# A change to a kernel

A Trainium2 kernel in Tile for eight cores. Each change is traced through the code before it is run; then its result is given, and at the end why.

## The inputs

From the reference program:

~~~python
kernel_name = 'mk_seq_preln_d1_jaxref_r4_531247'
_drawn_inputs = setup_float32
def setup_float32(seed: int=0):
    np.random.seed(seed)
    _w = jnp.asarray
    def _L0_attn_setup():
        import jax, jax.numpy as jnp
        import numpy as np
        D_MODEL = 256
        NHEAD = 16
        HEAD_DIM = D_MODEL // NHEAD
        key = jax.random.key(0)
        ks = jax.random.split(key, 5)
        s = 1.0 / np.sqrt(D_MODEL)
        x = jax.random.normal(ks[0], (4, 512, D_MODEL), dtype=jnp.float32)
        W_qkv = jax.random.uniform(ks[1], (D_MODEL, 3 * D_MODEL), jnp.float32, -s, s)
        b_qkv = jax.random.uniform(ks[2], (3 * D_MODEL,), jnp.float32, -s, s)
        W_out = jax.random.uniform(ks[3], (D_MODEL, D_MODEL), jnp.float32, -s, s)
        b_out = jax.random.uniform(ks[4], (D_MODEL,), jnp.float32, -s, s)
        return {'x': x, 'W_qkv': W_qkv, 'b_qkv': b_qkv, 'W_out': W_out, 'b_out': b_out}
    _L0_attn_in = _L0_attn_setup()
    def _L0_ffn_setup():
        import jax, jax.numpy as jnp
        import numpy as np
        B, L, D, H, E, TOP_K = (4, 512, 256, 1024, 8, 2)
        LN_EPS = 1e-05
        key = jax.random.key(0)
        ks = jax.random.split(key, 8)
        x = jax.random.normal(ks[0], (B, L, D), dtype=jnp.float32)
        gate_w = jax.random.normal(ks[1], (D, E), dtype=jnp.float32) / np.sqrt(D)
        w1 = jax.random.normal(ks[2], (E, D, H), dtype=jnp.float32) / np.sqrt(D)
        b1 = jnp.zeros((E, H), dtype=jnp.float32)
        w2 = jax.random.normal(ks[3], (E, H, D), dtype=jnp.float32) / np.sqrt(H)
        b2 = jnp.zeros((E, D), dtype=jnp.float32)
        gamma = jnp.ones((D,), dtype=jnp.float32)
        beta = jnp.zeros((D,), dtype=jnp.float32)
        return {'x': x, 'gate_w': gate_w, 'w1': w1, 'b1': b1, 'w2': w2, 'b2': b2, 'gamma': gamma, 'beta': beta}
    _L0_ffn_in = _L0_ffn_setup()
    _d = {'L0_attn_x': _L0_attn_in['x'], 'L0_attn_W_qkv': _L0_attn_in['W_qkv'], 'L0_attn_b_qkv': _L0_attn_in['b_qkv'], 'L0_attn_W_out': _L0_attn_in['W_out'], 'L0_attn_b_out': _L0_attn_in['b_out'], 'L0_ffn_gate_w': _L0_ffn_in['gate_w'], 'L0_ffn_w1': _L0_ffn_in['w1'], 'L0_ffn_b1': _L0_ffn_in['b1'], 'L0_ffn_w2': _L0_ffn_in['w2'], 'L0_ffn_b2': _L0_ffn_in['b2'], 'L0_ffn_gamma': _L0_ffn_in['gamma'], 'L0_ffn_beta': _L0_ffn_in['beta']}
    _x0 = _d['L0_attn_x']
    _d['L0_attn_x'] = jax.random.normal(jax.random.fold_in(jax.random.key(0), 1), (8, 512, 256), dtype=_x0.dtype)
    del _x0
    return _d
def setup_float32(seed=0):
    import zlib
    import numpy as np
    out = dict(_drawn_inputs(seed))
    spreads = {'L0_ffn_b1': (0.0, 0.314),
     'L0_ffn_b2': (0.0, 0.1),
     'L0_ffn_gamma': (1.0, 0.2),
     'L0_ffn_beta': (0.0, 0.1)}
    factors = {}
    for name, (base, spread) in spreads.items():
        noise = np.random.default_rng([zlib.crc32(name.encode()), seed]).standard_normal(out[name].shape)
        drawn = base * np.exp(spread * noise) if base else spread * noise
        out[name] = jnp.asarray(drawn.astype(out[name].dtype))
    for name, factor in factors.items():
        out[name] = (out[name] * factor).astype(out[name].dtype)
    return out
def setup_inputs():
    return {k: jnp.asarray(v).astype(jnp.bfloat16) for k, v in setup_float32(0).items()}
~~~

## The kernel

This version passes the check below.

~~~python
import numpy as np
import ml_dtypes
from concourse import mybir
from concourse.libnrt import CoreAddress, get_dma_mask_from_physical
from concourse.replica_groups import logical_to_physical_core_id
F32 = mybir.dt.float32
BF16 = mybir.dt.bfloat16
U32 = mybir.dt.uint32
ALU = mybir.AluOpType
ACTF = mybir.ActivationFunctionType
ENG = mybir.EngineType
CAP = 112
EPS = 1e-5
def input_shard_spec():
    return {"L0_attn_x": (("core_a", "core_b", "hbm"), None, None)}
def _consts():
    i = np.arange(128)
    ident = np.eye(128)
    cmask = (i[None, :] >= i[:, None]).astype(np.float64)
    tri = (i[:, None] <= i[None, :]).astype(np.float64)
    ones = np.ones((128, 128))
    iota1 = np.tile(np.arange(1, CAP + 1)[None], (128, 1))
    b = np.concatenate([ident, cmask, tri, ones, iota1], 1).astype(ml_dtypes.bfloat16)
    par = (i // 16) % 2
    f = np.concatenate(
        [np.tile(np.arange(8)[None], (128, 1)), (1 - par)[:, None], par[:, None], -0.5 * np.ones((128, 4))], 1
    ).astype(np.float32)
    return b, f
def kernel(tc, ins, outs):
    nc = tc.nc
    V, S, G, T, SY = nc.vector, nc.scalar, nc.gpsimd, nc.tensor, nc.sync
    x_d = ins["L0_attn_x"]
    wqkv_d, bqkv_d = ins["L0_attn_W_qkv"], ins["L0_attn_b_qkv"]
    wout_d, bout_d = ins["L0_attn_W_out"], ins["L0_attn_b_out"]
    gw_d, w1_d, b1_d = ins["L0_ffn_gate_w"], ins["L0_ffn_w1"], ins["L0_ffn_b1"]
    w2_d, b2_d = ins["L0_ffn_w2"], ins["L0_ffn_b2"]
    ga_d, be_d = ins["L0_ffn_gamma"], ins["L0_ffn_beta"]
    out = outs[0]
    cb_np, cf_np = _consts()
    cb_d = nc.inline_tensor(cb_np, name="cb_table")
    cf_d = nc.inline_tensor(cf_np, name="cf_table")
    with (
        tc.sbuf_pool(name="cst", bufs=1) as cp,
        tc.sbuf_pool(name="wk", bufs=2) as wp,
        tc.sbuf_pool(name="pt", bufs=6) as ptp,
        tc.psum_pool(name="ps2", bufs=2) as ps2,
        tc.psum_pool(name="ps1", bufs=2) as ps1,
        tc.psum_pool(name="psa", bufs=2) as psa,
    ):
        def big():
            return ps2.tile([128, 2, 512], F32, tag="big", name="big")
        def small(shape, dt=F32):
            return ps1.tile(shape, dt, tag="small", name="small")
        def accp(shape):
            return psa.tile(shape, F32, tag="acc", name="acc")
        x_sb = cp.tile([128, 4, 256], BF16, name="x_sb")
        cb = cp.tile([128, cb_np.shape[1]], BF16, name="cb")
        cf = cp.tile([128, cf_np.shape[1]], F32, name="cf")
        wqkv = cp.tile([128, 2, 768], BF16, name="wqkv")
        rows = cp.tile([128, 128], BF16, name="rows")
        brow = cp.tile([128, 768], BF16, name="brow")
        warm = cp.tile([128, 512], BF16, name="warm")
        epsc = cp.tile([128, 1], F32, name="epsc")
        V.memset(warm[:], 0.0)
        V.memset(epsc[:], EPS)
        V.memset(rows[:], 0.0)
        V.memset(brow[:], 0.0)
        xr = x_d[0].rearrange("(t p) d -> p t d", p=128)
        SY.dma_start(out=x_sb[:, 0, :], in_=xr[:, 0, :])
        S.dma_start(out=x_sb[:, 1, :], in_=xr[:, 1, :])
        S.dma_start(out=cb[:], in_=cb_d[:, :])
        SY.dma_start(out=wqkv[:], in_=wqkv_d[:, :].rearrange("(k p) n -> p k n", p=128))
        SY.dma_start(out=x_sb[:, 2:4, :], in_=xr[:, 2:4, :])
        SY.dma_start(out=cf[:], in_=cf_d[:, :])
        SY.dma_start(out=brow[0:1, :], in_=bqkv_d[None, :])
        bo = cp.tile([128, 256], BF16, name="bo")
        SY.dma_start(out=bo[:], in_=bout_d[None, :].to_broadcast([128, 256]))
        SY.dma_start(out=rows[0:64, :], in_=b1_d[:, :].rearrange("e (m p) -> (e m) p", p=128))
        SY.dma_start(out=rows[64:66, :], in_=ga_d[:].rearrange("(k p) -> k p", p=128))
        SY.dma_start(out=rows[66:68, :], in_=be_d[:].rearrange("(k p) -> k p", p=128))
        wout = cp.tile([128, 2, 256], BF16, name="wout")
        SY.dma_start(out=wout[:], in_=wout_d[:, :].rearrange("(k p) n -> p k n", p=128))
        gw = cp.tile([128, 2, 8], BF16, name="gw")
        SY.dma_start(out=gw[:], in_=gw_d[:, :].rearrange("(k p) n -> p k n", p=128))
        b2p = cp.tile([128, 256], BF16, name="b2p")
        G.memset(b2p[:], 0.0)
        SY.dma_start(out=b2p[0:8, :], in_=b2_d[:, :])
        w1s = [cp.tile([128, 2, 1024], BF16, name=f"w1s{e}") for e in range(8)]
        w2s = [cp.tile([128, 8, 256], BF16, name=f"w2s{e}") for e in range(8)]
        for e in range(8):
            SY.dma_start(out=w1s[e][:], in_=w1_d[e].rearrange("(k p) n -> p k n", p=128))
            SY.dma_start(out=w2s[e][:], in_=w2_d[e].rearrange("(k p) n -> p k n", p=128))
        ident, cmask, tri, ones = (cb[:, i * 128:(i + 1) * 128] for i in range(4))
        iota1 = cb[:, 512:512 + CAP]
        iota8 = cf[:, 0:8]
        pare, paro = cf[:, 8:9], cf[:, 9:10]
        mhalf = cf[:, 10:14]
        Wp = cp.tile([128, 4, 128], BF16, name="Wp")
        G.memset(Wp[:], 0.0)
        vA = cp.tile([128, 4, 16, 17], BF16, name="vA")
        G.memset(vA[:, :, :, 16:17], 1.0)
        mv = cp.tile([128, 4, 2], F32, name="mv")
        xn = cp.tile([128, 4, 256], BF16, name="xn")
        xnT = [cp.tile([128, 2, 256], BF16, name=f"xnT{h}") for h in range(2)]
        qT = [[cp.tile([128, 256], BF16, name=f"qT{j}{h}") for h in range(2)] for j in range(2)]
        kT = [[[cp.tile([128, 256], BF16, name=f"kT{j}{p}{h}") for h in range(2)] for p in range(2)] for j in range(2)]
        cols = cp.tile([128, 68], F32, name="cols")
        O = [cp.tile([128, 2, 256], BF16, name=f"O{h}") for h in range(2)]
        x1 = [cp.tile([128, 2, 256], F32, name=f"x1{h}") for h in range(2)]
        mine = [cp.tile([128, 2, 256], BF16, name=f"mine{h}") for h in range(2)]
        xres = [cp.tile([128, 2, 256], F32, name=f"xres{h}") for h in range(2)]
        gwg = cp.tile([128, 2, 2, 8], BF16, name="gwg")
        bebc = cp.tile([128, 2, 128], BF16, name="bebc")
        b1f = cols[:, 0:64]
        gabf = cols[:, 64:68]
        lnt = {}
        sd2 = cp.tile([128, 1], F32, name="sd2")
        def ln_bn(half, i):
            if i == 0:
                lnt["st", half] = wp.tile([128, 2, 6], F32, name="st")
            V.bn_stats(lnt["st", half][:, i, :], x_sb[:, 2 * half + i, :])
        def ln_stats(half):
            t0 = 2 * half
            rs = wp.tile([128, 2], F32, name="rs")
            for i in range(2):
                V.bn_aggr(mv[:, t0 + i, :], lnt["st", half][:, i, :])
            if half == 0:
                sd = wp.tile([128, 2], F32, name="sd")
                S.activation(sd[:], mv[:, t0:t0 + 2, 1], ACTF.Sqrt, bias=epsc[:])
                S.activation(sd2[:], epsc[:], ACTF.Exp)
                V.reciprocal(rs[:], sd[:])
            else:
                ve = wp.tile([128, 2], F32, name="ve")
                V.tensor_scalar_add(ve[:], mv[:, t0:t0 + 2, 1], EPS)
                G.tensor_tensor(rs[:], ve[:], mhalf[:, 0:2], op=ALU.pow)
            lnt[half] = rs
        def ln_apply(half):
            for i in range(2):
                t = 2 * half + i
                V.tensor_scalar(
                    xn[:, t, :], x_sb[:, t, :], mv[:, t, 0:1], lnt[half][:, i:i + 1], ALU.subtract, ALU.mult
                )
        def ln_transpose(half):
            for i in range(2):
                tp = small([128, 2, 128], BF16)
                for k in range(2):
                    T.transpose(tp[:, k, :], xn[:, 2 * half + i, k * 128:(k + 1) * 128], ident)
                if half == 0 and i == 0:
                    S.copy(xnT[half][:, :, i * 128:(i + 1) * 128], tp[:])
                else:
                    V.tensor_copy(xnT[half][:, :, i * 128:(i + 1) * 128], tp[:])
        def colconst():
            pc = small([128, 128], BF16)
            T.transpose(pc[:], rows[:], ident)
            V.tensor_copy(cols[:], pc[:, 0:68])
        def laterconst():
            g32 = wp.tile([128, 2, 8], F32, name="g32")
            gwf = wp.tile([128, 2, 8], F32, name="gwf")
            G.tensor_copy(gwf[:], gw[:])
            G.tensor_tensor(g32[:], gwf[:], gabf[:, 0:2, None].to_broadcast([128, 2, 8]), op=ALU.mult)
            G.tensor_copy(gwg[:, 0], g32[:])
            G.tensor_tensor(gwg[:, 1], g32[:], gwg[:, 0], op=ALU.subtract)
            G.tensor_copy(bebc[:], gabf[:, 2:4, None].to_broadcast([128, 2, 128]))
        def residual(h):
            for i in range(2):
                G.tensor_tensor(xres[h][:, i, :], x_sb[:, 2 * h + i, :], bo[:], op=ALU.add)
        def proj(dst, half, c0):
            for k in range(2):
                T.matmul(
                    dst, wqkv[:, k, c0:c0 + 128], xnT[half][:, k, :], start=k == 0, stop=False, skip_group_check=True
                )
            for i in range(2):
                T.matmul(
                    dst[:, i * 128:(i + 1) * 128], brow[:, c0:c0 + 128], ones, start=False, stop=i == 1,
                    skip_group_check=True,
                )
        def qk_mm(half, j):
            if (half, j) == (0, 1):
                pk, pq = accp([128, 256])[:], accp([128, 256])[:]
            else:
                pk, pq = small([128, 256])[:], small([128, 256])[:]
            proj(pk, half, 256 + j * 128)
            proj(pq, half, j * 128)
            lnt["pk", half, j], lnt["pq", half, j] = pk, pq
        def k_evac(half, j, p, on_act=False):
            src, s = lnt["pk", half, j], (pare, paro)[p]
            if on_act:
                S.activation(kT[j][p][half][:], src, ACTF.Copy, scale=s)
            else:
                V.tensor_scalar(kT[j][p][half][:], src, s, None, ALU.mult)
        def q_evac(half, j, on_act=False):
            (S.copy if on_act else V.tensor_copy)(qT[j][half][:], lnt["pq", half, j])
        def v_proj(half, i):
            t = 2 * half + i
            pv = small([128, 256])
            T.matmul(pv[:], ones, brow[:, 512:768], start=True, stop=False)
            for k in range(2):
                T.matmul(
                    pv[:], xnT[half][:, k, i * 128:(i + 1) * 128], wqkv[:, k, 512:768], start=False, stop=k == 1
                )
            V.tensor_copy(vA[:, t, :, 0:16], pv[:].rearrange("p (h d) -> p h d", d=16))
        def qk(dst, h, kt, half, q0, q1):
            j, hh = divmod(h, 8)
            r0 = 32 * (hh // 2)
            ks = kT[j][hh % 2][kt // 2]
            T.matmul(
                dst, ks[r0:r0 + 32, (kt % 2) * 128:(kt % 2 + 1) * 128], qT[j][half][r0:r0 + 32, q0:q1], start=True, stop=True,
                skip_group_check=True,
            )
        PAIRS = [(g, hs) for g in range(2) for hs in ((0, 2), (4, 6), (1, 3), (5, 7))]
        UNITS = [(0, 1, p) for p in range(8)] + [(1, ty, p) for p in range(8) for ty in range(2)]
        pts, pos = {}, {}
        def qkexp(u):
            half, diag, p = UNITS[u]
            g, hs = PAIRS[p]
            sp = big()
            kt0 = 2 * half if diag else 0
            ncol = 384 if diag else 512
            for i, hh in enumerate(hs):
                qk(sp[:, i, 0:256], g * 8 + hh, kt0, half, 0, 256)
            for i, hh in enumerate(hs):
                if diag:
                    qk(sp[:, i, 256:384], g * 8 + hh, kt0 + 1, half, 128, 256)
                else:
                    qk(sp[:, i, 256:512], g * 8 + hh, kt0 + 1, half, 0, 256)
            pt = ptp.tile([128, 2, 4, 128], BF16, tag="pt", name="pt")
            S.activation(
                pt[:].rearrange("p h b c -> p h (b c)")[:, :, 0:ncol], sp[:, :, 0:ncol], ACTF.Exp, scale=0.25
            )
            pts[u] = pt
        def mask(u):
            half, diag, p = UNITS[u]
            if diag:
                dv = pts[u][:, :, 0:3:2, :]
                (G if p % 2 != half else V).tensor_tensor(
                    dv, dv, cmask[:, None, None, :].to_broadcast([128, 2, 2, 128]), op=ALU.mult
                )
        def poview(half, g):
            return pos[half, g][:, 0:272].rearrange("p (t h d) -> p t h d", t=2, d=17)
        def keep(u):
            half, diag, p = UNITS[u]
            T.matmul(
                pos[half, PAIRS[p][0]][:, 272:512], warm[:, 0:128], warm[:, 0:240], start=False, stop=False,
                skip_group_check=True,
            )
        def pv(u):
            half, diag, p = UNITS[u]
            g, hs = PAIRS[p]
            first = p % 4 == 0 and diag == 1 - half
            if (half == 0 or diag == 0) and p % 4 == 0:
                pos[half, g] = accp([128, 512])
            po, pt = poview(half, g), pts.pop(u)
            kt0 = 2 * half if diag else 0
            for i, hh in enumerate(hs):
                if diag:
                    work = ((0, kt0, 0), (1, kt0, 1), (1, kt0 + 1, 2))
                else:
                    work = ((0, 0, 0), (1, 0, 1), (0, 1, 2), (1, 1, 3))
                for n, (qt, kt, b) in enumerate(work):
                    last = p % 4 == 3 and diag and i == 1 and n == 2
                    T.matmul(
                        po[:, qt, hh, :], pt[:, i, b], vA[:, kt, g * 8 + hh, :], start=first and i == 0 and n == 0,
                        stop=bool(last), skip_group_check=True,
                    )
        def norm(half, g):
            po = poview(half, g)
            rc = wp.tile([128, 2, 8], F32, name="rc")
            V.reciprocal(rc[:], po[:, :, :, 16])
            V.tensor_tensor(
                O[half][:, :, g * 128:(g + 1) * 128].rearrange("p t (h d) -> p t h d", d=16), po[:, :, :, 0:16],
                rc[:, :, :, None].to_broadcast([128, 2, 8, 16]), op=ALU.mult,
            )
        state = {}
        def middle(half):
            t0 = 2 * half
            mv2 = wp.tile([128, 2, 2], F32, name="mv2")
            oTs = []
            for i in range(2):
                tp = small([128, 2, 128], BF16)
                for g in range(2):
                    T.transpose(tp[:, g, :], O[half][:, i, g * 128:(g + 1) * 128], ident)
                oT = wp.tile([128, 2, 128], BF16, name="oT")
                V.tensor_copy(oT[:], tp[:])
                oTs.append(oT)
            yield
            for i in range(2):
                pp = small([128, 256])
                for g in range(2):
                    T.matmul(pp[:], oTs[i][:, g, :], wout[:, g, :], start=g == 0, stop=g == 1)
                V.tensor_tensor(x1[half][:, i, :], pp[:], xres[half][:, i, :], op=ALU.add)
                s2 = wp.tile([128, 6], F32, name="s2")
                V.bn_stats(s2[:], x1[half][:, i, :])
                V.bn_aggr(mv2[:, i, :], s2[:])
            va = wp.tile([128, 2, 2], F32, name="va")
            V.tensor_scalar(va[:, 1, :], mv2[:, :, 1], 1.0 + EPS, EPS * EPS, ALU.mult, ALU.add)
            V.tensor_scalar_add(va[:, 0, :], mv2[:, :, 1], EPS)
            r = wp.tile([128, 2, 2], F32, name="r")
            G.tensor_tensor(r[:, 1, :], va[:, 1, :], mhalf[:, 0:2], op=ALU.pow)
            G.tensor_tensor(r[:, 0, :], va[:, 0, :], mhalf[:, 0:2], op=ALU.pow)
            r2b = wp.tile([128, 2, 256], BF16, name="r2b")
            for i in range(2):
                V.tensor_scalar(r2b[:, i, :], x1[half][:, i, :], mv2[:, i, 0:1], r[:, 1, i:i + 1], ALU.subtract, ALU.mult)
            yield
            tp = small([128, 2, 256], BF16)
            for i in range(2):
                for k in range(2):
                    T.transpose(tp[:, k, i * 128:(i + 1) * 128], r2b[:, i, k * 128:(k + 1) * 128], ident)
            r2T = wp.tile([128, 2, 256], BF16, name="r2T")
            V.tensor_copy(r2T[:], tp[:])
            yield
            pl = small([128, 2, 8])
            for i in range(2):
                for k in range(2):
                    T.matmul(pl[:, i, :], bebc[:, k, :], gw[:, k, :], start=k == 0, stop=False, skip_group_check=True)
                for k in range(2):
                    for s in range(2):
                        T.matmul(
                            pl[:, i, :], r2T[:, k, i * 128:(i + 1) * 128], gwg[:, s, k, :], start=False,
                            stop=k == 1 and s == 1, skip_group_check=True,
                        )
            lg = wp.tile([128, 2, 8], F32, name="lg")
            V.tensor_copy(lg[:], pl[:])
            mx = wp.tile([128, 2, 8], F32, name="mx")
            ix = wp.tile([128, 2, 8], U32, name="ix")
            for i in range(2):
                V.max(mx[:, i, :], lg[:, i, :])
            for i in range(2):
                V.max_index(ix[:, i, :], mx[:, i, :], lg[:, i, :])
            ixf = wp.tile([128, 2, 2], F32, name="ixf")
            V.tensor_copy(ixf[:], ix[:, :, 0:2])
            M = wp.tile([128, 2, 2, 8], F32, name="M")
            for i in range(2):
                V.tensor_tensor(
                    M[:, i, :, :], iota8[:, None, :].to_broadcast([128, 2, 8]),
                    ixf[:, i, :, None].to_broadcast([128, 2, 8]), op=ALU.is_equal,
                )
            mk = wp.tile([128, 2, 8], BF16, name="mk")
            V.tensor_tensor(mk[:], M[:, :, 0, :], M[:, :, 1, :], op=ALU.add)
            dl = wp.tile([128, 2], F32, name="dl")
            V.tensor_tensor(dl[:], mx[:, :, 0], mx[:, :, 1], op=ALU.subtract)
            th = wp.tile([128, 2], F32, name="th")
            S.activation(th[:], dl[:], ACTF.Tanh, scale=0.5)
            yield
            pm = small([128, 2, 8])
            T.matmul(pm[:, 0, :], tri, mk[:, 0, :], start=True, stop=True, skip_group_check=True)
            T.matmul(pm[:, 1, :], ones, mk[:, 0, :], start=True, stop=False, skip_group_check=True)
            T.matmul(pm[:, 1, :], tri, mk[:, 1, :], start=False, stop=True, skip_group_check=True)
            ps = wp.tile([128, 2, 8], BF16, name="ps")
            V.tensor_tensor(ps[:], pm[:], mk[:], op=ALU.mult)
            sel = [[wp.tile([128, 4, CAP], BF16, name=f"sel{i}{q}") for q in range(2)] for i in range(2)]
            for q in range(2):
                for i in range(2):
                    V.tensor_tensor(
                        sel[i][q][:], iota1[:, None, :].to_broadcast([128, 4, CAP]),
                        ps[:, i, q * 4:(q + 1) * 4, None].to_broadcast([128, 4, CAP]), op=ALU.is_equal,
                    )
            yield
            XT = [wp.tile([128, 2, 4, CAP], BF16, name=f"XT{q}") for q in range(2)]
            for q in range(2):
                for k in range(2):
                    px = small([128, 4, CAP])
                    for i in range(2):
                        T.matmul(px[:], r2b[:, i, k * 128:(k + 1) * 128], sel[i][q][:], start=i == 0, stop=i == 1)
                    if k == 1 and q == 1:
                        S.activation(
                            XT[q][:, k], px[:], ACTF.Identity, scale=gabf[:, k:k + 1], bias=gabf[:, 2 + k:3 + k]
                        )
                    else:
                        V.tensor_scalar(
                            XT[q][:, k], px[:], gabf[:, k:k + 1], gabf[:, 2 + k:3 + k], ALU.mult, ALU.add
                        )
                if q == 0:
                    yield
            ww = wp.tile([128, 2, 2], F32, name="ww")
            V.tensor_scalar(ww[:, :, 0], th[:], 0.5, 0.5, ALU.mult, ALU.add)
            V.tensor_scalar(ww[:, :, 1], th[:], -0.5, 0.5, ALU.mult, ALU.add)
            wt = wp.tile([128, 2, 2, 8], F32, name="wt")
            V.tensor_tensor(wt[:], M[:], ww[:, :, :, None].to_broadcast([128, 2, 2, 8]), op=ALU.mult)
            V.tensor_tensor(Wp[:, t0:t0 + 2, 0:8], wt[:, :, 0, :], wt[:, :, 1, :], op=ALU.add)
            swT = [wp.tile([128, 2, 256], BF16, name=f"swT{e2}") for e2 in range(4)]
            state[half] = dict(XT=XT, swT=swT, sel=sel, r=r, mv2=mv2)
            yield
        def post_dispatch(half):
            st_ = state[half]
            sel, r, mv2 = st_["sel"], st_["r"], st_["mv2"]
            t0 = 2 * half
            selw = [[wp.tile([128, 4, CAP], BF16, name=f"selw{i}{q}") for q in range(2)] for i in range(2)]
            for q in range(2):
                for i in range(2):
                    G.tensor_tensor(
                        selw[i][q][:], sel[i][q][:],
                        Wp[:, t0 + i, q * 4:(q + 1) * 4, None].to_broadcast([128, 4, CAP]), op=ALU.mult,
                    )
            base = wp.tile([128, 2, 256], F32, name="base")
            ab = wp.tile([128, 2, 2], F32, name="ab")
            G.tensor_scalar(ab[:, 0, :], r[:, 0, :], 1.0, 1.0, ALU.mult, ALU.add)
            G.tensor_tensor(ab[:, 1, :], r[:, 0, :], mv2[:, :, 0], op=ALU.mult)
            G.tensor_scalar(ab[:, 1, :], ab[:, 1, :], -1.0, 0.0, ALU.mult, ALU.add)
            for i in range(2):
                G.tensor_scalar(base[:, i, :], x1[half][:, i, :], ab[:, 0, i:i + 1], ab[:, 1, i:i + 1], ALU.mult, ALU.add)
            st_["selw"], st_["base"] = selw, base
            pw = small([128, 2, 128], BF16)
            for i in range(2):
                T.transpose(pw[:, i, :], Wp[:, t0 + i, :], ident)
            WT = wp.tile([128, 2, 128], BF16, name="WT")
            V.tensor_copy(WT[:], pw[:])
            st_["WT"] = WT
            yield
            for e2 in range(4):
                pst = small([128, 2, 256], BF16)
                for f in range(2):
                    e = e2 * 2 + f
                    for i in range(2):
                        T.transpose(pst[0:CAP, f, i * 128:(i + 1) * 128], st_["selw"][i][e // 4][:, e % 4, :], ident)
                V.tensor_copy(st_["swT"][e2][0:CAP], pst[0:CAP])
                yield
        hts, ys = {}, {}
        def ffn1(half, e):
            ph = big()
            hT = wp.tile([128, 8, CAP], BF16, name="hT", bufs=3)
            XT = state[half]["XT"][e // 4]
            for m in range(8):
                dst = ph[:, m // 4, (m % 4) * CAP:(m % 4 + 1) * CAP]
                for k in range(2):
                    T.matmul(
                        dst, w1s[e][:, k, m * 128:(m + 1) * 128], XT[:, k, e % 4, :], start=k == 0, stop=k == 1,
                        skip_group_check=True,
                    )
            for m in range(8):
                src = ph[:, m // 4, (m % 4) * CAP:(m % 4 + 1) * CAP]
                S.activation(hT[:, m, :], src, ACTF.Gelu, bias=b1f[:, e * 8 + m:e * 8 + m + 1])
            hts[half, e] = hT
        def ffn2(half, e):
            hT = hts.pop((half, e))
            py = small([128, 256])
            for m in range(8):
                T.matmul(py[0:CAP, :], hT[:, m, :], w2s[e][:, m, :], start=m == 0, stop=m == 7)
            y = wp.tile([128, 256], BF16, name="y", bufs=3)
            V.tensor_copy(y[0:CAP, :], py[0:CAP, :])
            ys[half, e] = y
        def comb(half, e):
            st_ = state[half]
            if e == 0:
                st_["acc"] = accp([128, 2, 256])
                for i in range(2):
                    T.matmul(st_["acc"][:, i, :], st_["WT"][:, i, :], b2p[:], start=i == 0, stop=False, skip_group_check=True)
            acc, y = st_["acc"], ys.pop((half, e))
            for i in range(2):
                T.matmul(
                    acc[:, i, :], st_["swT"][e // 2][0:CAP, e % 2, i * 128:(i + 1) * 128], y[0:CAP, :], start=False,
                    stop=e == 7, skip_group_check=True,
                )
            if e == 7:
                V.tensor_tensor(mine[half][:], acc[:], st_["base"][:], op=ALU.add)
        gath = [cp.tile([128, 7, 512], BF16, name=f"gath{h}") for h in range(2)]
        def exchange(cc, h):
            src = mine[h][:].rearrange("p t d -> p (t d)")
            for arm in tc.SwitchCoreId([ENG.Pool, ENG.SP, ENG.Activation], n=128):
                rank = arm.logical % 8
                here = int(arm) % 128
                root = arm.logical - rank
                if rank == 0:
                    cc.wait_entry_barrier(synchronizes=[])
                    slots = {}
                    for r in range(1, 8):
                        m = get_dma_mask_from_physical(logical_to_physical_core_id(root + r, arm.node_id_4), here)
                        q = 0 if h == 0 else r
                        slots.setdefault(q, []).append((r, bin(m).count("1")))
                    SY.dma_start(out=outv(0, h), in_=mine[h][:])
                    for q, lst in slots.items():
                        cc.wait_inc(cc.sems[q], sum(c for _, c in lst), acquire=[gath[h][:, r - 1, :] for r, _ in lst])
                    for r in range(1, 8):
                        (SY, S)[r % 2].dma_start(
                            out=outv(r, h), in_=gath[h][:, r - 1, :].rearrange("p (t d) -> p t d", t=2)
                        )
                else:
                    there = logical_to_physical_core_id(root, arm.node_id_4)
                    to = CoreAddress.from_physical(there)
                    cc.remote_dma(
                        gath[h][:, rank - 1, :], src, remote_sem=cc.sems[0 if h == 0 else rank], pid=to.pnc,
                        routing_id=to.rid, dma_engine_mask=get_dma_mask_from_physical(here, there),
                    )
        def outv(r, h):
            return out[r, h * 256:(h + 1) * 256, :].rearrange("(t p) d -> p t d", p=128)
        def step(gen, n=1):
            for _ in range(n):
                next(gen, None)
        with tc.manual_schedule(engines={ENG.PE, ENG.Activation, ENG.DVE, ENG.Pool}):
            S.activation(sd2[:], epsc[:], ACTF.Sqrt)
            pwm = small([128, 512])
            for _ in range(9):
                T.matmul(pwm[:], warm[:, 0:128], warm[:], start=True, stop=True)
            ln_bn(0, 0)
            ln_bn(0, 1)
            ln_stats(0)
            ln_apply(0)
            ln_bn(1, 0)
            ln_transpose(0)
            ln_bn(1, 1)
            ln_stats(1)
            qk_mm(0, 0)
            k_evac(0, 0, 0)
            q_evac(0, 0, on_act=True)
            k_evac(0, 0, 1)
            mA, mB = middle(0), middle(1)
            pA, pB = post_dispatch(0), post_dispatch(1)
            def aux(sl):
                if sl == 1:
                    qk_mm(0, 1)
                    k_evac(0, 1, 0)
                    q_evac(0, 1, on_act=True)
                    v_proj(0, 0)
                    v_proj(0, 1)
                elif sl == 2:
                    ln_apply(1)
                elif sl == 3:
                    k_evac(0, 1, 1)
                elif sl == 4:
                    ln_transpose(1)
                elif sl == 5:
                    qk_mm(1, 0)
                    k_evac(1, 0, 0)
                    q_evac(1, 0)
                elif sl == 6:
                    v_proj(1, 0)
                    norm(0, 0)
                elif sl == 7:
                    k_evac(1, 0, 1)
                    v_proj(1, 1)
                    residual(0)
                elif sl == 8:
                    qk_mm(1, 1)
                    k_evac(1, 1, 0)
                    q_evac(1, 1)
                elif sl == 9:
                    k_evac(1, 1, 1)
                    colconst()
                    laterconst()
                elif sl == 10:
                    norm(0, 1)
                elif sl == 11:
                    step(mA)
                elif sl == 12:
                    step(mA)
                elif sl == 16:
                    step(mA)
                elif sl == 17:
                    step(mA)
                elif sl == 18:
                    norm(1, 0)
                    residual(1)
                elif sl == 19:
                    step(mA)
                elif sl == 22:
                    step(mA)
                elif sl == 23:
                    step(mA)
            LAG = 3
            BUSY = (12, 22, 23)
            PVS = {4: (0,), 5: (1, 2), 6: (3,), 8: (4,), 9: (5, 6), 10: (7,)}
            for sl in range(24 + LAG):
                if sl < 24:
                    qkexp(sl)
                if 1 <= sl <= 24:
                    mask(sl - 1)
                for u in PVS.get(sl, (sl - LAG,) if sl > 10 else ()):
                    pv(u)
                if sl > 10 and sl not in BUSY:
                    keep(sl - LAG)
                aux(sl)
            norm(1, 1)
            ffn1(0, 0)
            step(mB)
            ffn1(0, 1)
            step(pA)
            order = [(h, e) for h in range(2) for e in range(8)]
            cc_cm = tc.collective(replica_groups=[list(range(8))], shared_outs=[g[:] for g in gath], sems=8)
            cc = cc_cm.__enter__()
            for n in range(16 + 1):
                if n + 2 < 16:
                    h, e = order[n + 2]
                    if (h, e) == (1, 0):
                        step(mB, 10)
                        step(pB, 1)
                    ffn1(h, e)
                if n < 16:
                    ffn2(*order[n])
                if n >= 1:
                    comb(*order[n - 1])
                if n < 4:
                    step(pA)
                if n < 5:
                    step(mB)
                if 7 <= n < 11:
                    step(pB)
                if n == 12:
                    exchange(cc, 0)
            exchange(cc, 1)
            cc_cm.__exit__(None, None, None)
~~~

## The check

Each version is built for the chip and then run in the instruction-level simulator with its race detector on. The run must end, and the outputs must be finite and agree with the reference within bounds. A version can fail by a data race, a semaphore race, a deadlock, NaN or inf, wrong values, a read of memory that it has not written, or a refusal by the build. The simulator fills memory that was never written with NaN and refuses most reads of bytes that still belong to an earlier tile. Tile gives a tile its slot at its first write; tiles of one tag take their slots in the order in which the code first writes them, while other ready work may be reordered; a deadlock over slots is found when the kernel is built.

## Change 1, to the kernel above

~~~diff
--- before.py
+++ after.py
@@ -9,8 +9,10 @@
 ALU = mybir.AluOpType
 ACTF = mybir.ActivationFunctionType
 ENG = mybir.EngineType
+AXX = mybir.AxisListType.X
 CAP = 112
 EPS = 1e-5
+SUM_LO, SUM_HI = 1e-26, 1e26
 def input_shard_spec():
     return {"L0_attn_x": (("core_a", "core_b", "hbm"), None, None)}
 def _consts():
@@ -39,6 +41,8 @@
     cb_np, cf_np = _consts()
     cb_d = nc.inline_tensor(cb_np, name="cb_table")
     cf_d = nc.inline_tensor(cf_np, name="cf_table")
+    big_np = np.where(np.arange(128)[None, :] <= np.arange(128)[:, None], 3e38, -3e38).astype(np.float32)
+    big_d = nc.inline_tensor(big_np, name="big_table")
     with (
         tc.sbuf_pool(name="cst", bufs=1) as cp,
         tc.sbuf_pool(name="wk", bufs=2) as wp,
@@ -114,6 +118,8 @@
         b1f = cols[:, 0:64]
         gabf = cols[:, 64:68]
         lnt = {}
+        rcall = cp.tile([128, 4, 16], F32, name="rcall")
+        cnt = cp.tile([128, 2], F32, name="cnt")
         sd2 = cp.tile([128, 1], F32, name="sd2")
         def ln_bn(half, i):
             if i == 0:
@@ -264,14 +270,23 @@
                     )
         def norm(half, g):
             po = poview(half, g)
-            rc = wp.tile([128, 2, 8], F32, name="rc")
-            V.reciprocal(rc[:], po[:, :, :, 16])
+            rc = rcall[:, half * 2 + g, :].rearrange("p (t h) -> p t h", t=2)
+            V.reciprocal(rc, po[:, :, :, 16])
             V.tensor_tensor(
                 O[half][:, :, g * 128:(g + 1) * 128].rearrange("p t (h d) -> p t h d", d=16), po[:, :, :, 0:16],
                 rc[:, :, :, None].to_broadcast([128, 2, 8, 16]), op=ALU.mult,
             )
         state = {}
-        def middle(half):
+        wpf = cp.tile([128, 4, 8], F32, name="wpf")
+        def routing_weights(half, M, th):
+            ww = wp.tile([128, 2, 2], F32, name="ww")
+            V.tensor_scalar(ww[:, :, 0], th[:], 0.5, 0.5, ALU.mult, ALU.add)
+            V.tensor_scalar(ww[:, :, 1], th[:], -0.5, 0.5, ALU.mult, ALU.add)
+            wt = wp.tile([128, 2, 2, 8], F32, name="wt")
+            V.tensor_tensor(wt[:], M[:], ww[:, :, :, None].to_broadcast([128, 2, 2, 8]), op=ALU.mult)
+            V.tensor_tensor(Wp[:, 2 * half:2 * half + 2, 0:8], wt[:, :, 0, :], wt[:, :, 1, :], op=ALU.add)
+            return wt
+        def middle(half, dense=False):
             t0 = 2 * half
             mv2 = wp.tile([128, 2, 2], F32, name="mv2")
             oTs = []
@@ -340,11 +355,17 @@
             V.tensor_tensor(dl[:], mx[:, :, 0], mx[:, :, 1], op=ALU.subtract)
             th = wp.tile([128, 2], F32, name="th")
             S.activation(th[:], dl[:], ACTF.Tanh, scale=0.5)
+            if dense:
+                wt = routing_weights(half, M, th)
+                V.tensor_tensor(wpf[:, t0:t0 + 2, :], wt[:, :, 0, :], wt[:, :, 1, :], op=ALU.add)
+                state[half] = dict(r2T=r2T, r=r, mv2=mv2)
+                return
             yield
             pm = small([128, 2, 8])
             T.matmul(pm[:, 0, :], tri, mk[:, 0, :], start=True, stop=True, skip_group_check=True)
             T.matmul(pm[:, 1, :], ones, mk[:, 0, :], start=True, stop=False, skip_group_check=True)
             T.matmul(pm[:, 1, :], tri, mk[:, 1, :], start=False, stop=True, skip_group_check=True)
+            V.reduce_max(cnt[:, half:half + 1], pm[:, 1, :], axis=AXX)
             ps = wp.tile([128, 2, 8], BF16, name="ps")
             V.tensor_tensor(ps[:], pm[:], mk[:], op=ALU.mult)
             sel = [[wp.tile([128, 4, CAP], BF16, name=f"sel{i}{q}") for q in range(2)] for i in range(2)]
@@ -371,15 +392,19 @@
                         )
                 if q == 0:
                     yield
-            ww = wp.tile([128, 2, 2], F32, name="ww")
-            V.tensor_scalar(ww[:, :, 0], th[:], 0.5, 0.5, ALU.mult, ALU.add)
-            V.tensor_scalar(ww[:, :, 1], th[:], -0.5, 0.5, ALU.mult, ALU.add)
-            wt = wp.tile([128, 2, 2, 8], F32, name="wt")
-            V.tensor_tensor(wt[:], M[:], ww[:, :, :, None].to_broadcast([128, 2, 2, 8]), op=ALU.mult)
-            V.tensor_tensor(Wp[:, t0:t0 + 2, 0:8], wt[:, :, 0, :], wt[:, :, 1, :], op=ALU.add)
+            routing_weights(half, M, th)
             swT = [wp.tile([128, 2, 256], BF16, name=f"swT{e2}") for e2 in range(4)]
             state[half] = dict(XT=XT, swT=swT, sel=sel, r=r, mv2=mv2)
             yield
+        def residual_base(half, r, mv2):
+            base = wp.tile([128, 2, 256], F32, name="base")
+            ab = wp.tile([128, 2, 2], F32, name="ab")
+            G.tensor_scalar(ab[:, 0, :], r[:, 0, :], 1.0, 1.0, ALU.mult, ALU.add)
+            G.tensor_tensor(ab[:, 1, :], r[:, 0, :], mv2[:, :, 0], op=ALU.mult)
+            G.tensor_scalar(ab[:, 1, :], ab[:, 1, :], -1.0, 0.0, ALU.mult, ALU.add)
+            for i in range(2):
+                G.tensor_scalar(base[:, i, :], x1[half][:, i, :], ab[:, 0, i:i + 1], ab[:, 1, i:i + 1], ALU.mult, ALU.add)
+            return base
         def post_dispatch(half):
             st_ = state[half]
             sel, r, mv2 = st_["sel"], st_["r"], st_["mv2"]
@@ -391,13 +416,7 @@
                         selw[i][q][:], sel[i][q][:],
                         Wp[:, t0 + i, q * 4:(q + 1) * 4, None].to_broadcast([128, 4, CAP]), op=ALU.mult,
                     )
-            base = wp.tile([128, 2, 256], F32, name="base")
-            ab = wp.tile([128, 2, 2], F32, name="ab")
-            G.tensor_scalar(ab[:, 0, :], r[:, 0, :], 1.0, 1.0, ALU.mult, ALU.add)
-            G.tensor_tensor(ab[:, 1, :], r[:, 0, :], mv2[:, :, 0], op=ALU.mult)
-            G.tensor_scalar(ab[:, 1, :], ab[:, 1, :], -1.0, 0.0, ALU.mult, ALU.add)
-            for i in range(2):
-                G.tensor_scalar(base[:, i, :], x1[half][:, i, :], ab[:, 0, i:i + 1], ab[:, 1, i:i + 1], ALU.mult, ALU.add)
+            base = residual_base(half, r, mv2)
             st_["selw"], st_["base"] = selw, base
             pw = small([128, 2, 128], BF16)
             for i in range(2):
@@ -452,7 +471,7 @@
                 )
             if e == 7:
                 V.tensor_tensor(mine[half][:], acc[:], st_["base"][:], op=ALU.add)
-        gath = [cp.tile([128, 7, 512], BF16, name=f"gath{h}") for h in range(2)]
+        gath = [cp.tile([128, 8, 512], BF16, name=f"gath{h}") for h in range(2)]
         def exchange(cc, h):
             src = mine[h][:].rearrange("p t d -> p (t d)")
             for arm in tc.SwitchCoreId([ENG.Pool, ENG.SP, ENG.Activation], n=128):
@@ -468,20 +487,130 @@
                         slots.setdefault(q, []).append((r, bin(m).count("1")))
                     SY.dma_start(out=outv(0, h), in_=mine[h][:])
                     for q, lst in slots.items():
-                        cc.wait_inc(cc.sems[q], sum(c for _, c in lst), acquire=[gath[h][:, r - 1, :] for r, _ in lst])
+                        cc.wait_inc(cc.sems[q], sum(c for _, c in lst), acquire=[gath[h][:, r, :] for r, _ in lst])
                     for r in range(1, 8):
                         (SY, S)[r % 2].dma_start(
-                            out=outv(r, h), in_=gath[h][:, r - 1, :].rearrange("p (t d) -> p t d", t=2)
+                            out=outv(r, h), in_=gath[h][:, r, :].rearrange("p (t d) -> p t d", t=2)
                         )
                 else:
                     there = logical_to_physical_core_id(root, arm.node_id_4)
                     to = CoreAddress.from_physical(there)
                     cc.remote_dma(
-                        gath[h][:, rank - 1, :], src, remote_sem=cc.sems[0 if h == 0 else rank], pid=to.pnc,
+                        gath[h][:, rank, :], src, remote_sem=cc.sems[0 if h == 0 else rank], pid=to.pnc,
                         routing_id=to.rid, dma_engine_mask=get_dma_mask_from_physical(here, there),
                     )
         def outv(r, h):
             return out[r, h * 256:(h + 1) * 256, :].rearrange("(t p) d -> p t d", p=128)
+        fl = cp.tile([128, 16], F32, name="fl")
+        frecv = cp.tile([128, 8, 16], F32, name="frecv")
+        fi = cp.tile([128, 1], mybir.dt.int32, name="fi")
+        def local_flag():
+            ok1 = wp.tile([128, 64], F32, name="ok1")
+            ok2 = wp.tile([128, 64], F32, name="ok2")
+            oks = wp.tile([128, 4], F32, name="oks")
+            bad = wp.tile([128, 1], BF16, name="bad")
+            rcf = rcall[:].rearrange("p a b -> p (a b)")
+            V.tensor_scalar(ok1[:], rcf, SUM_HI, None, ALU.is_le)
+            V.tensor_scalar(ok2[:], rcf, SUM_LO, None, ALU.is_ge)
+            V.tensor_tensor(ok1[:], ok1[:], ok2[:], op=ALU.mult)
+            V.tensor_reduce(oks[:, 0:1], ok1[:], axis=AXX, op=ALU.min)
+            V.tensor_scalar(oks[:, 1:3], cnt[:], float(CAP), None, ALU.is_le)
+            V.tensor_tensor(oks[:, 0:1], oks[:, 0:1], oks[:, 1:2], op=ALU.mult)
+            V.tensor_tensor(oks[:, 0:1], oks[:, 0:1], oks[:, 2:3], op=ALU.mult)
+            V.tensor_scalar(bad[:], oks[:, 0:1], -1.0, 1.0, ALU.mult, ALU.add)
+            pf = small([128, 1])
+            T.matmul(pf[:], ones, bad[:], start=True, stop=True)
+            V.tensor_copy(fl[:], pf[:].to_broadcast([128, 16]))
+        def share_flag(cc):
+            cc.remote_dma_broadcast_einops(frecv[:], fl[:], remote_sem=cc.sems[8], repeat="R p f -> S p R f")
+            cc.wait_inc(cc.sems[8], 16, acquire=[frecv[:]])
+        def global_flag():
+            fm = wp.tile([128, 1], F32, name="fm")
+            V.reduce_max(fm[:], frecv[:].rearrange("p r f -> p (r f)"), axis=AXX)
+            V.tensor_copy(fi[:], fm[:])
+        def exact_path():
+            bigm = cp.tile([128, 128], F32, name="bigm")
+            SY.dma_start(out=bigm[:], in_=big_d[:, :])
+            for t in range(4):
+                half, i = divmod(t, 2)
+                L = (t + 1) * 128
+                for h in range(16):
+                    j, hh = divmod(h, 8)
+                    r0 = 32 * (hh // 2)
+                    sp = big()
+                    for kh in range(half + 1):
+                        T.matmul(
+                            sp[:, 0, kh * 256:(kh + 1) * 256], qT[j][half][r0:r0 + 32, i * 128:(i + 1) * 128],
+                            kT[j][hh % 2][kh][r0:r0 + 32, :], start=True, stop=True, skip_group_check=True,
+                        )
+                    sf = wp.tile([128, 512], F32, name="sf")
+                    V.tensor_copy(sf[:, 0:L], sp[:, 0, 0:L])
+                    V.tensor_tensor(sf[:, L - 128:L], sf[:, L - 128:L], bigm[:], op=ALU.min)
+                    nm = wp.tile([128, 1], F32, name="nm")
+                    V.reduce_max(nm[:], sf[:, 0:L], axis=AXX)
+                    V.tensor_scalar(sf[:, 0:L], sf[:, 0:L], nm[:], None, ALU.subtract)
+                    pb = wp.tile([128, 512], BF16, name="pb")
+                    S.activation(pb[:, 0:L], sf[:, 0:L], ACTF.Exp, scale=0.25)
+                    tp = small([128, 4, 128], BF16)
+                    for kt in range(t + 1):
+                        T.transpose(tp[:, kt, :], pb[:, kt * 128:(kt + 1) * 128], ident)
+                    pT = wp.tile([128, 4, 128], BF16, name="pT")
+                    V.tensor_copy(pT[:, 0:t + 1, :], tp[:, 0:t + 1, :])
+                    po = accp([128, 512])
+                    for kt in range(t + 1):
+                        T.matmul(po[:, 0:17], pT[:, kt, :], vA[:, kt, h, :], start=kt == 0, stop=kt == t)
+                    rc = wp.tile([128, 1], F32, name="rcx")
+                    V.reciprocal(rc[:], po[:, 16:17])
+                    V.tensor_scalar(O[half][:, i, h * 16:(h + 1) * 16], po[:, 0:16], rc[:], None, ALU.mult)
+            for half in range(2):
+                for _ in middle(half, dense=True):
+                    pass
+                st_ = state[half]
+                base = residual_base(half, st_["r"], st_["mv2"])
+                xT = wp.tile([128, 2, 256], BF16, name="xT")
+                for k in range(2):
+                    V.tensor_scalar(
+                        xT[:, k, :], st_["r2T"][:, k, :], gabf[:, k:k + 1], gabf[:, 2 + k:3 + k], ALU.mult, ALU.add
+                    )
+                for i in range(2):
+                    pw = small([128, 128], BF16)
+                    T.transpose(pw[:], Wp[:, 2 * half + i, :], ident)
+                    WT = wp.tile([128, 128], BF16, name="WTx")
+                    V.tensor_copy(WT[:], pw[:])
+                    pb2 = accp([128, 512])
+                    T.matmul(pb2[:, 0:256], WT[:], b2p[:], start=True, stop=True)
+                    V.tensor_tensor(base[:, i, :], base[:, i, :], pb2[:, 0:256], op=ALU.add)
+                for e in range(8):
+                    hx = wp.tile([128, 8, 256], BF16, name="hx", bufs=1)
+                    for m in range(8):
+                        ph = small([128, 256])
+                        for k in range(2):
+                            T.matmul(
+                                ph[:], w1s[e][:, k, m * 128:(m + 1) * 128], xT[:, k, :], start=k == 0, stop=k == 1
+                            )
+                        S.activation(hx[:, m, :], ph[:], ACTF.Gelu, bias=b1f[:, e * 8 + m:e * 8 + m + 1])
+                    for i in range(2):
+                        py = accp([128, 512])
+                        for m in range(8):
+                            T.matmul(
+                                py[:, 0:256], hx[:, m, i * 128:(i + 1) * 128], w2s[e][:, m, :], start=m == 0, stop=m == 7
+                            )
+                        V.scalar_tensor_tensor(
+                            base[:, i, :], py[:, 0:256], wpf[:, 2 * half + i, e:e + 1], base[:, i, :], op0=ALU.mult,
+                            op1=ALU.add,
+                        )
+                V.tensor_copy(mine[half][:], base[:])
+            for h in range(2):
+                with tc.collective(replica_groups=[list(range(8))], shared_outs=[gath[h][:]], sems=1) as cx:
+                    inc = cx.remote_dma_broadcast_einops(
+                        gath[h][:], mine[h][:].rearrange("p t d -> p (t d)"), remote_sem=cx.sems[0],
+                        repeat="R p f -> S p R f",
+                    )
+                    cx.wait_inc(cx.sems[0], inc, acquire=[gath[h][:]])
+                for b in range(8):
+                    (SY, S)[b % 2].dma_start(
+                        out=outv(b, h), in_=gath[h][:, b, :].rearrange("p (t d) -> p t d", t=2)
+                    )
         def step(gen, n=1):
             for _ in range(n):
                 next(gen, None)
@@ -574,7 +703,7 @@
             ffn1(0, 1)
             step(pA)
             order = [(h, e) for h in range(2) for e in range(8)]
-            cc_cm = tc.collective(replica_groups=[list(range(8))], shared_outs=[g[:] for g in gath], sems=8)
+            cc_cm = tc.collective(replica_groups=[list(range(8))], shared_outs=[gath[0][:], gath[1][:], frecv[:]], sems=9)
             cc = cc_cm.__enter__()
             for n in range(16 + 1):
                 if n + 2 < 16:
@@ -593,7 +722,16 @@
                     step(mB)
                 if 7 <= n < 11:
                     step(pB)
+                if n == 9:
+                    local_flag()
+                if n == 11:
+                    share_flag(cc)
                 if n == 12:
                     exchange(cc, 0)
+                if n == 14:
+                    global_flag()
             exchange(cc, 1)
             cc_cm.__exit__(None, None, None)
+        flag = nc.values_load(fi[0:1, 0:1], min_val=0, max_val=128)
+        with tc.If(flag > 0, preferred_fallthrough_block=False):
+            exact_path()
~~~

### Trace

1. The hunks, in order.
   - Constants `AXX`, `SUM_LO`, `SUM_HI`, and the inline table `big_d` [128,128] F32.
   - New `cst` tiles `rcall` [128,4,16] and `cnt` [128,2].
   - `norm` puts reciprocals in `rcall` instead of the `rc` tile.
   - `routing_weights` is split out of `middle`; new `wpf`; `middle` gains `dense`.
   - `V.reduce_max(cnt[:, half:half + 1], pm[:, 1, :])` is added while `pm` (tag `small`) is live.
   - `residual_base` is split out of `post_dispatch`.
   - `gath` grows from 7 to 8 slots, indexed by `r`/`rank` instead of `r - 1`/`rank - 1`.
   - `fl`, `frecv`, `fi`, `local_flag`, `share_flag`, `global_flag` and `exact_path` are new.
   - The collective takes `frecv[:]` as a third shared output and `sems=9`.
   - Calls come at n = 9, 11, 14; `values_load` and `tc.If` follow the collective.

2. `norm`. Is the view right? `rcall[:, half * 2 + g, :]` is 16 wide and splits to t=2, h=8, the shape of `po[:, :, :, 16]`. The four calls (0,0), (0,1), (1,0), (1,1) use rows 0, 1, 2, 3, so all 64 columns are written by the `norm(1, 1)` before the expert loop. The multiply reads the view just written on VectorE, and Tile tracks that dependence. No row is overwritten.

3. The moved blocks. `routing_weights` makes `ww`, `wt` and `Wp` where the removed lines stood, with `M` and `th` passed in; `2 * half` equals `t0`. With `dense` False the returned `wt` is dropped. `residual_base` issues the same GpSimd instructions after `selw`. The removed lines contain no wait. These blocks are equivalent.

4. `cnt`. `pm[:, 1, :]` is ones·mk0 + tri·mk1, so partition 127 carries the totals over 256 tokens and other partitions carry less. The operand is one PSUM input to VectorE with an fp32 SBUF output, which is legal. Column 0 is written by `mA` before the loop; column 1 by `step(mB, 10)` when n + 2 = 8, so n = 6. Both precede n = 9.

5. `local_flag` at n = 9. `ok1` and `ok2` are [128,64] comparisons of `rcf`; `oks[:, 0:1]` gets the minimum; `oks[:, 1:3]` comes from `cnt`; column 3 is neither written nor read. `bad` is 0 or 1 in BF16. `pf` = ones·bad sums 128 partitions into every row, at most 128, held in fp32 PSUM. Could `pf` starve tag `small`? Earlier tiles of this trip, `py` and `pst`, are each copied out by VectorE before `pf` appears in program order. `pf` itself is copied to `fl` by the next VectorE instruction, so its slot frees. No cycle forms.

6. Does the reference data set the flag? Row sums of `exp(0.25·s)` with at least one key are far from 1e26 and 1e-26 for inputs of this scale. Counts average 256·2/8 = 64 per expert against CAP 112. The passing version drops tokens over 112, so its agreement suggests no large overflow. Both branches are meant to compute the same function, so the branch mainly decides which code executes.

7. `share_flag` at n = 11. It broadcasts `fl` into `frecv[:, R, :]` on each core and waits for 16 on `cc.sems[8]`. Index 8 is inside `sems=9`, while `exchange` uses 0 (half 0) and 1 to 7 (half 1), so no other increment reaches it. Is 16 the right amount? `exact_path` uses the returned `inc`, whereas this line is a literal. Eight senders at two engines each (sixteen engines over eight destinations) make 16, which fits. The helper's own accounting is not printed, and the Trainium skill does not say. Too small a count would be a race, too large a hang; nothing printed contradicts 16.

8. Ordering between cores. Each core sends its flag before it waits for the other cores' flags, and the flag's value depends only on local work up to n = 9. Exchange 0 comes after it at n = 12. No core's flag depends on another core's `mine`, so the cycle asked about is absent. GpSimd's `selw` and `base` work for half 1 is issued at n = 6, ahead of the wait, so the blocked queue does not hold up `comb`.

9. `global_flag` at n = 14: `reduce_max` over 8·16 = 128 fp32 columns, then a cast to int32. `frecv` is named in `acquire=[frecv[:]]`, which orders the VectorE read after arrival. The self slot is covered if R spans all eight ranks, as the eight-slot destination and `repeat` string indicate. The maximum is 128, matching `max_val=128`.

10. `gath`. Sender rank r writes slot r, the root acquires slot r, and the output DMA reads slot r, for r = 1, 4, 7 alike. Slot 0 is unwritten in `exchange` and unread there. In `exact_path` the broadcast fills all eight before the reads of b = 0 to 7. The indices agree.

11. `exact_path` must build even if skipped. First trip t=0, h=0: L=128, kh=0 only, one 256-column matmul; reads stop at column 128. Middle t=2, h=9: L=384, two matmuls fill 512 columns; `tp[:, 0:3]` is written and read. Last t=3, h=15: L=512, j=1, hh=7, r0=96, one full 2 KiB bank. Keys and queries both start at r0. `sf` is masked on its last 128 columns with lower-triangular `bigm`; −3e38 minus the row maximum stays finite. Evacuations use VectorE or ScalarE; no GpSimd instruction touches PSUM.

12. Dense FFN. `middle(half, dense=True)` returns with `r2T`, `r`, `mv2` stored and `wpf` written. `hx` has one buffer; expert e's readers precede e+1's writes in order, so it is reusable. `Wp` columns 8 to 127 were zeroed by GpSimd, so the transpose reads written bytes. `scalar_tensor_tensor` has one PSUM tensor, an SBUF scalar and an SBUF tensor, legal as the PSUM page allows one PSUM tensor input. Its accumulation lands in fp32 `base`.

13. Space. Growth is about 18 KiB per partition (`sf` 4, `hx` 4, `pb` 2, `pT` 2, `xT` 2, `gath` 2, small ones). The former total is roughly 175 KiB, leaving it well under the 208 KiB that the Trainium skill's page "SBUF — State Buffer" gives as usable. PSUM stays at 4 + 2 + 2 = 8 banks since no tag was added and no new tile is larger than its tag's slot.

14. The branch. `flag` derives from the maximum over all cores' flags, so every core takes the same arm and the nested collectives cannot split. `fi` is written before `values_load` in program order and Tile orders that read.

15. Weighing. No certain fault was found. The riskiest new access is VectorE's read of `frecv`, closed by `wait_inc(cc.sems[8], 16, acquire=[frecv[:]])` if 16 is the full amount. Remaining risk lies in that literal and in building collectives inside the conditional. A pass is forecast.

Verdict before the run: it passes the check (chance of passing: 73 in 100).

### Result

The version passed the check.

## Why change 1 passed

A near version was refused by the build:

~~~text
ValueError: Not enough space for pool "pt" with 12 kb per partition, max_allocated=0 in MemoryType.SB. There was 5.53125 kb per partition left
Pool allocated at kernel.py:57
~~~

From that version to this one (the hunks that bear on the fault; 2 others are left out):

~~~diff
--- before.py
+++ after.py
@@ -472,5 +472,5 @@
             if e == 7:
                 V.tensor_tensor(mine[half][:], acc[:], st_["base"][:], op=ALU.add)
-        gath = [cp.tile([128, 7, 512], BF16, name=f"gath{h}") for h in range(2)]
+        gath = [cp.tile([128, 8, 512], BF16, name=f"gath{h}") for h in range(2)]
         def exchange(cc, h):
             src = mine[h][:].rearrange("p t d -> p (t d)")
@@ -582,5 +582,5 @@
                     V.tensor_tensor(base[:, i, :], base[:, i, :], pb2[:, 0:256], op=ALU.add)
                 for e in range(8):
-                    hx = wp.tile([128, 8, 256], BF16, name="hx")
+                    hx = wp.tile([128, 8, 256], BF16, name="hx", bufs=1)
                     for m in range(8):
                         ph = small([128, 256])
@@ -601,18 +601,15 @@
                         )
                 V.tensor_copy(mine[half][:], base[:])
-            every = cp.tile([128, 8, 1024], BF16, name="every")
-            minec = cp.tile([128, 2, 512], BF16, name="minec")
             for h in range(2):
-                V.tensor_copy(minec[:, h, :], mine[h][:].rearrange("p t d -> p (t d)"))
-            with tc.collective(replica_groups=[list(range(8))], shared_outs=[every[:]], sems=1) as cx:
-                inc = cx.remote_dma_broadcast_einops(
-                    every[:], minec[:].rearrange("p h d -> p (h d)"), remote_sem=cx.sems[0], repeat="R p f -> S p R f"
-                )
-                cx.wait_inc(cx.sems[0], inc, acquire=[every[:]])
-            for b in range(8):
-                (SY, S)[b % 2].dma_start(
-                    out=out[b].rearrange("(t p) d -> p t d", p=128),
-                    in_=every[:, b, :].rearrange("p (t d) -> p t d", t=4),
-                )
+                with tc.collective(replica_groups=[list(range(8))], shared_outs=[gath[h][:]], sems=1) as cx:
+                    inc = cx.remote_dma_broadcast_einops(
+                        gath[h][:], mine[h][:].rearrange("p t d -> p (t d)"), remote_sem=cx.sems[0],
+                        repeat="R p f -> S p R f",
+                    )
+                    cx.wait_inc(cx.sems[0], inc, acquire=[gath[h][:]])
+                for b in range(8):
+                    (SY, S)[b % 2].dma_start(
+                        out=outv(b, h), in_=gath[h][:, b, :].rearrange("p (t d) -> p t d", t=2)
+                    )
         def step(gen, n=1):
             for _ in range(n):
~~~

The riskiest place was SBUF space: `exact_path` is built even if the branch is skipped, so its tiles take room.

The near version's message says that pool `pt` needs 12 kb per partition (`bufs=6` tiles of 2 KiB) and 5.53125 are left, so it was 6.47 KiB short. The differing lines account for this:
- `every`, [128, 8, 1024] BF16, took 16 KiB.
- `minec` took 2 KiB.
- `hx` at the pool's two buffers took 8 KiB; `bufs=1` takes 4.
- Each `gath` grows from 7 to 8 KiB, which costs 2 KiB in all.

The net saving is 16 + 2 + 4 − 2 = 20 KiB. That leaves about 25.5 KiB before `pt` and about 13.5 after it. Removing `every` and `minec` alone would have sufficed.

The broadcast now lands in the existing `gath[h]`, whose eighth slot exists for that. The deciding rule, that all pools must fit in a partition, comes from the message.

The flag exchange also holds. In this repeat broadcast each of 8 senders adds 2 to every receiver's semaphore, hence the 16 in `cc.wait_inc(cc.sems[8], 16, acquire=[frecv[:]])`. That call makes VectorE's later read of `frecv` wait. Whether the simulated inputs enter `exact_path` is not shown, so its values count as not run.

On a chip. No chip run of this version is shown, and a pass in the simulator leaves that open.

The trace in hindsight. Step 13 decided it, but on an estimate: "roughly 175 KiB" was never added up. Its growth of about 18 KiB is near the recount (16 in the named tiles, about 3 in small ones).

Step 4, false: column 1 "by `step(mB, 10)`", "so n = 6". The `pm` segment is the fifth `step(mB)`: one call precedes the loop, so it runs at n = 3. It still precedes n = 9.

Step 8, false: "the blocked queue". `wait_inc` by default executes nothing and holds no engine.

Step 7 left 16 to an unprinted helper; two per sender settles it. Step 6 guessed at the data, and the result does not show the branch taken. The doubt about building collectives inside the conditional is settled: it builds.

To carry over. When a fallback path is added under a runtime branch, add its tiles to the per-partition SBUF total in bytes, times their buffers, including pools allocated for the main path; check whether its receive buffer reuses an existing tile.
